# A change to a kernel

A Trainium2 kernel in raw Bass for eight cores. Each change is traced through the code before it is run; then its result is given, and at the end why.

## The inputs

The reference program's inputs, by name, type and shape, before any split over the cores:

~~~text
L0_attn_x: float32 [4, 4096, 2048]
L0_attn_Wq: float32 [2048, 2048]
L0_attn_Wk: float32 [512, 2048]
L0_attn_Wv: float32 [512, 2048]
L0_attn_Wo: float32 [2048, 2048]
L0_attn_lambda_q1: float32 [64]
L0_attn_lambda_k1: float32 [64]
L0_attn_lambda_q2: float32 [64]
L0_attn_lambda_k2: float32 [64]
L0_attn_ln_w: float32 [128]
L0_ffn_shared_w1: float32 [2, 2048, 1408]
L0_ffn_shared_b1: float32 [2, 1408]
L0_ffn_shared_w2: float32 [2, 1408, 2048]
L0_ffn_shared_b2: float32 [2, 2048]
L0_ffn_routed_w1: float32 [16, 2048, 1408]
L0_ffn_routed_b1: float32 [16, 1408]
L0_ffn_routed_w2: float32 [16, 1408, 2048]
L0_ffn_routed_b2: float32 [16, 2048]
L0_ffn_centroids: float32 [16, 2048]
L0_ffn_bias: float32 [16]
~~~

## The kernel

This version passes the check below. Parts that the changes do not touch are left out, as marked.

~~~python
import math
import contextlib
import numpy as np
import ml_dtypes
import concourse.bass as bass
import concourse.mybir as mybir
from concourse.bass_utils import run_bass_kernel_spmd
F32 = mybir.dt.float32
BF16 = mybir.dt.bfloat16
I32 = mybir.dt.int32
AF = mybir.ActivationFunctionType
ALU = mybir.AluOpType
AX = mybir.AxisListType
P = 128
D = 2048
T = 4096
OWN = 2048
DFF = 1408
NRE = 16
NSH = 2
# ... lines 21 to 27 left out
TS = 256
NT = 47
# ... lines 30 to 37 stand in the diff
    xseq = nc.dram_tensor("xseq", [T, D], F32, kind="ExternalInput").ap()
    wqT = nc.dram_tensor("wqT", [D, D], F32, kind="ExternalInput").ap()
    wkT = nc.dram_tensor("wkT", [D, 512], F32, kind="ExternalInput").ap()
# ... lines 41 to 50 left out
    ident_in = nc.dram_tensor("ident", [P, P], BF16, kind="ExternalInput").ap()
# ... lines 52 to 54 left out
    tile_in = nc.dram_tensor("tileno", [P, NT], F32, kind="ExternalInput").ap()
    exp_in = nc.dram_tensor("expno", [P, NRE], F32, kind="ExternalInput").ap()
    row1_in = nc.dram_tensor("row1", [P, FC], F32, kind="ExternalInput").ap()
# ... lines 58 to 75 stand in the diff
    passing = []
    def passing_sem(name):
        passing.append(nc.alloc_semaphore(name=name))
        return passing[-1]
    def glob(name, shape, dt=F32):
        return es.enter_context(nc.sbuf_tensor(name, shape, dt))
    ident = glob("g_ident", [P, P], BF16)
# ... lines 83 to 195 left out
    s_slot0 = sem("slots_zeroed")
    s_acc0 = sem("sums_zeroed")
# ... lines 198 to 286 left out
            def to_fm(n):
                G = n // 2
                for part in range(2):
                    eng.wait_ge(s_tr[part], n + 1)
                    if n % 2 == 1 and G >= 2:
                        eng.wait_ge(s_vmm, 2 * (G - 1))
                    eng.tensor_copy(
                        out=xf4[:, xf_place(n), 8 * part:8 * part + 8, :],
                        in_=psT[part].ap().rearrange("p (c f) -> p c f", f=128),
                    ).then_inc(s_ev[part], 1)
# ... lines 297 to 306 left out
            def transposes(n):
                eng.wait_ge(s_xln, n + 1)
                for part in range(2):
                    if n >= 1:
                        eng.wait_ge(s_ev[part], n)
                    for c in range(8):
                        ins = eng.transpose(
                            out=psT[part][:, c * 128:(c + 1) * 128],
                            in_=xln[:, (8 * part + c) * 128:(8 * part + c + 1) * 128],
                            identity=ident[:])
                    ins.then_inc(s_tr[part], 1)
# ... lines 318 to 395 left out
    s2 = lambda name, shape, dt=F32: es2.enter_context(nc.sbuf_tensor(name, shape, dt))
# ... lines 397 to 400 left out
    qb = [s2(f"p2_q{i}", [P, 512], BF16) for i in range(NQB)]
    pb = [s2(f"p2_p{i}", [P, 1024], BF16) for i in range(4)]
    dif = s2("p2_dif", [P, 1024])
# ... lines 404 to 409 stand in the diff
    lrms = s2("p2_lrms", [P, 8])
    rrms = s2("p2_rrms", [P, 8])
    ysb = s2("p2_ysb", [P, D])
# ... lines 413 to 416 left out
    rsy = s2("p2_rsy", [P, 1])
    S_ps = p2t("p2_s", [P, 2048])
    pv_ps = p2t("p2_pv", [P, 1536])
# ... lines 420 to 425 stand in the diff
    s_msk = sem("masked")
# ... lines 427 to 454 left out
    NU = 64
    first_step = [0]
    first_mask = [0]
    for U in range(NU):
# ... lines 459 to 465 left out
    with nc.Block("ph2") as blk:
# ... lines 467 to 470 left out
        def wo_chunk(U):
            w = U - WO_LAG
# ... lines 473 to 478 stand in the diff
            for U in range(NU):
                upto = PIECES1 + (NPIECE - PIECES1) * first_step[U + 1] // first_step[NU]
                eng.wait_ge(s_exp, first_step[U] + 1)
# ... lines 482 to 492 stand in the diff
                eng.wait_ge(s_qst[i], 16 * 16)
# ... lines 494 to 496 left out
                              in_=q_scr[u, :, g * 512:(g + 1) * 512]).then_inc(s_q[U % NQB], 16)
# ... lines 498 to 508 stand in the diff
                    tile += 1
# ... lines 510 to 512 left out
            while tile < 16:
                eng.wait_ge(s_xm, tile + 1)
                eng.dma_start(out=xmid_scr[tile], in_=xo[:]).then_inc(s_xmw, 16)
# ... lines 516 to 520 left out
        def p2_tensor(eng):
            def scores(U, j):
# ... lines 523 to 528 left out
                for r in range(2):
                    for slot, i0, col in STEPS[U // 16][j][0]:
                        width = 512 - 128 * i0
                        at = (n % 2) * 1024 + r * 512 + col
# ... lines 533 to 560 left out
            def transposes(m):
                eng.wait_ge(s_abf, m + 1)
                if wo_done[0] > 0:
                    eng.wait_ge(s_yev, wo_done[0])
                for b in range(8):
                    ins = eng.transpose(out=sh_ps.ap().bitcast(BF16)[:, b * 128:(b + 1) * 128],
                                        in_=abf[:, b * 128:(b + 1) * 128], identity=ident[:])
                ins.then_inc(s_trp, 1)
                trp_done[0] = m + 1
# ... lines 570 to 689 left out
            def to_fm(m):
                eng.wait_ge(s_trp, m + 1)
                g = m // 8
                if g >= 2 and m % 8 == 0:
                    eng.wait_ge(s_womm, 16 * (g - 1))
                eng.tensor_copy(out=afm[g % 2][:, (m % 8) * 1024:(m % 8 + 1) * 1024],
                                in_=sh_ps.ap().bitcast(BF16)).then_inc(s_afm, 1)
# ... lines 697 to 766 left out
    s3 = lambda name, shape, dt: es3.enter_context(nc.sbuf_tensor(name, shape, dt))
    b1_sb = s3("p3_b1", [P, NEXP * FC], F32)
    b1t = s3("p3_b1t", [P, NT * FC], F32)
    b2_sb = s3("p3_b2", [NEXP, D], BF16)
    gT = s3("p3_gT", [NEXP, OWN], BF16)
# ... lines 772 to 782 stand in the diff
    idx2 = s3("p3_idx2", [P, NT * 4], I32)
    es3r = contextlib.ExitStack()
    sR = lambda name, shape, dt=F32: es3r.enter_context(nc.sbuf_tensor(name, shape, dt))
# ... lines 786 to 788 left out
    gk = sR("r_gk", [P, 64])
    tokno = sR("r_tokno", [P, 16], I32)
# ... lines 791 to 799 left out
    xfr = [sR(f"r_xf{i}", [P, D], BF16) for i in range(2)]
# ... lines 801 to 812 left out
    m01 = sR("r_m01", [P, 256])
    m23 = sR("r_m23", [P, 256])
# ... lines 815 to 822 left out
    sprod = [sR(f"r_sprod{k}", [P, 256]) for k in range(4)]
# ... lines 824 to 829 stand in the diff
    psT = [pR(f"r_psT{i}", [P, 1024], BF16) for i in range(2)]
# ... lines 831 to 845 left out
    s_rev = sem("r_xf_written")
# ... lines 847 to 849 left out
    s_rv = sem("r_vec_steps")
# ... lines 851 to 862 stand in the diff
            eng.memset(onesb[:], 1.0).then_inc(s_rone, 1)
            eng.memset(gT[:], 1.0).then_inc(s_rone, 1)
            eng.dma_start(out=centT_sb.ap().rearrange("p (c e) -> p c e", c=16),
# ... lines 866 to 878 stand in the diff
                    eng.dma_start(out=step8[:], in_=step_in).then_inc(s_rcs, 16)
                    eng.dma_start(out=tileno[:], in_=tile_in).then_inc(s_rcs, 16)
                    eng.dma_start(out=expno[:], in_=exp_in).then_inc(s_rcs, 16)
# ... lines 882 to 884 left out
                    eng.dma_start(out=b1_sb[:], in_=b1all).then_inc(s_rcs, 16)
# ... lines 886 to 899 stand in the diff
                eng.activation(out=lnr[:, n:n + 1], in_=m3sb[:, 2 * n + 1:2 * n + 2],
# ... lines 901 to 914 left out
        def r_tensor(eng):
            eng.wait_ge(s_rcg, 32)
            for n in range(16):
                b2 = n % 2
                eng.wait_ge(s_rx2, n + 1)
                for part in range(2):
                    if n >= 1:
                        eng.wait_ge(s_rev, 2 * n - 1 + part)
                    for c in range(8):
                        ins = eng.transpose(
                            out=psT[part][:, c * 128:(c + 1) * 128],
                            in_=x2bf[n % 4][:, (8 * part + c) * 128:(8 * part + c + 1) * 128],
                            identity=ident[:])
# ... lines 928 to 943 left out
            for n in range(16):
                if n > 0:
                    eng.wait_ge(s_rgT, n)
                eng.transpose(out=gt_ps[:], in_=gall[:, n * 16:(n + 1) * 16],
                              identity=ident[:]).then_inc(s_rgt, 1)
        def r_vector(eng):
            for n in range(16):
# ... lines 951 to 958 left out
                if n >= 1:
                    for part in range(2):
# ... lines 961 to 966 stand in the diff
                eng.wait_ge(s_rrs, n + 1)
# ... lines 968 to 970 left out
                eng.tensor_scalar(out=x2bf[buf][:], in0=xmt[buf][:],
                                  scalar1=m3sb[:, 2 * n:2 * n + 1], scalar2=r3sb[:, n:n + 1],
                                  op0=ALU.subtract, op1=ALU.mult).then_inc(s_rx2, 1)
# ... lines 974 to 979 stand in the diff
            def by_tile(t):
                return t.ap().rearrange("p (i e) -> p i e", e=16)
# ... lines 982 to 991 left out
            eng.tensor_scalar(out=score[:], in0=score[:], scalar1=1.0, scalar2=None,
                              op0=ALU.add).then_inc(s_rv, 1)
# ... lines 994 to 1124 left out
            eng.tensor_tensor(out=idx1.ap().rearrange("p (j c) -> p j c", c=FC),
                              in0=trow1.ap().unsqueeze(2).broadcast_to([P, NT, FC]),
                              in1=row1.ap().unsqueeze(1).broadcast_to([P, NT, FC]),
                              op=ALU.add).then_inc(s_rv, 1)
            eng.tensor_tensor(out=idx2.ap().rearrange("p (j c) -> p j c", c=4),
                              in0=trow2.ap().unsqueeze(2).broadcast_to([P, NT, 4]),
                              in1=row2.ap().unsqueeze(1).broadcast_to([P, NT, 4]),
                              op=ALU.add).then_inc(s_rv, 1)
            for k in range(4):
                eng.tensor_tensor(out=by_tile(gprod[k]), in0=by_tile(sel[k]),
                                  in1=over_e(gk.ap()[:, 16 * k:16 * k + 16]),
                                  op=ALU.mult).then_inc(s_rv, 1)
            n += 6
            eng.wait_ge(s_rv, n)
            eng.tensor_tensor(out=m01[:], in0=gprod[0][:], in1=gprod[1][:],
                              op=ALU.add).then_inc(s_rv, 1)
            eng.tensor_tensor(out=m23[:], in0=gprod[2][:], in1=gprod[3][:],
# ... lines 1142 to 1152 stand in the diff
            for c in range(FC):
                eng.tensor_tensor(out=tprod[c % 2].ap().rearrange("p (j e) -> p j e", e=16),
                                  in0=toh.ap().rearrange("p (j e) -> p j e", e=16),
                                  in1=b1v[:, :, c].unsqueeze(1).broadcast_to([P, NT, 16]),
                                  op=ALU.mult).then_inc(s_rv, 1)
                n += 1
                eng.wait_ge(s_rv, n)
                eng.reduce_sum(out=b1tv[:, :, c],
                               in_=tprod[c % 2].ap().rearrange("p (j e) -> p j e", e=16),
                               axis=AX.X).then_inc(s_rv, 1)
# ... lines 1163 to 1173 left out
    es3r.close()
    es3m = contextlib.ExitStack()
# ... lines 1176 to 1182 stand in the diff
    sost = sM("m_sost", [P, 2 * 512])
    bnz = [sM(f"m_bnz{i}", [P, 24]) for i in range(2)]
    mvz = [sM(f"m_mvz{i}", [P, 2]) for i in range(2)]
    vez = [sM(f"m_vez{i}", [P, 1]) for i in range(2)]
# ... lines 1187 to 1207 stand in the diff
    def last_w2(q):
        if q < 4:
            return w2.ap()[:, q * FC * 512:(q + 1) * FC * 512]
        at = (2 * FC * 512 if q < 6 else 0) + (q % 2) * FC * 512
        return w1.ap()[:, at:at + FC * 512]
    jobs = [("s", 0)] + [("r", j) for j in range(NT)] + [("s", 1)]
    h_at, y_at, w1_at, w2_at = {}, {}, {}, {}
# ... lines 1215 to 1219 left out
        kind, b = job
        h_at[job], y_at[job] = nh, ny
# ... lines 1222 to 1233 left out
    routed_h = h_at["s", 1]
    block_h = routed_h + 4 * FC
# ... lines 1236 to 1248 stand in the diff
    s_w1g = [sem(f"m_w1_gathered{i}") for i in range(FC)]
    s_w2g = [sem(f"m_w2_gathered{i}") for i in range(4)]
    s_h = sem("m_h")
    s_relu = sem("m_relu")
    s_y = sem("m_y")
    s_yevS = sem("m_y_evicted_first")
    s_yevR = sem("m_y_evicted")
    s_sos = [sem(f"m_sums_set{i}") for i in range(2)]
    s_yadd = [sem(f"m_y_added{i}") for i in range(2)]
    s_zlg = sem("m_sum_loaded0")
    s_xlg = sem("m_res_loaded0")
    s_zl = [sem(f"m_sum_loaded{i}") for i in (1, 2)]
    s_xl = [sem(f"m_res_loaded{i}") for i in (1, 2)]
# ... lines 1262 to 1264 left out
    s_mh = sem("m_minus_half")
# ... lines 1266 to 1271 stand in the diff
            last_w1 = eng.alloc_register("last_w1")
            last_row2 = eng.alloc_register("last_w2")
            eng.reg_mov(last_slot, NSLOT - 1)
            eng.reg_mov(last_tok, OWN - 1)
# ... lines 1276 to 1297 stand in the diff
                        eng.wait_ge(s_yadd[0], 16 * j)
                        eng.wait_ge(s_yadd[1], 16 * j)
# ... lines 1300 to 1307 stand in the diff
                job = ("r", j)
                for c in range(FC):
                    s, fills, free = w1_at[job, c]
                    eng.wait_ge(s_h, free)
                    eng.indirect_dma_start(
                        out=w1[:, c * 2048:(c + 1) * 2048], out_offset=None,
                        in_=w1in, in_offset=bass.IndirectOffsetOnAxis(
# ... lines 1315 to 1320 stand in the diff
                        out=w2[:, q * FC * 512:(q + 1) * FC * 512], out_offset=None,
                        in_=w2s, in_offset=bass.IndirectOffsetOnAxis(
# ... lines 1323 to 1330 stand in the diff
                    add_rows(j - 1)
            add_rows(NT - 1)
            for th in range(2):
                eng.wait_ge(s_yadd[th], 16 * NT)
            def load(f):
                if f > 0:
                    eng.wait_ge(s_out[0], 16 * f)
                eng.dma_start(out=xb[0], in_=xmid_scr[f]).then_inc(s_xlg, 16)
                eng.dma_start(out=zb[0], in_=acc_scr[f * P:(f + 1) * P, :]).then_inc(s_zlg, 16)
# ... lines 1340 to 1342 left out
            for n, f in enumerate(finish):
# ... lines 1344 to 1347 left out
                eng.dma_start(out=yout[f * P:(f + 1) * P, :], in_=zb[place[f]]).then_inc(
# ... lines 1349 to 1352 left out
            eng.wait_ge(s_out[0], 128)
            for i in (1, 2):
                eng.wait_ge(s_out[i], 64)
        def m_sync(eng):
            def shared_w1(b, ch):
                s, fills, free = w1_at[("s", b), ch]
                if free:
# ... lines 1360 to 1412 stand in the diff
            for q in (4, 5):
                eng.dma_start(out=last_w2(q), in_=w2_rows(q)).then_inc(s_w2l[q - 4], 16)
# ... lines 1415 to 1417 left out
                shared_w1(1, ch)
# ... lines 1419 to 1438 stand in the diff
                    eng.wait_ge(s_x2T, 32)
                for ch in range(2 * FC):
                    s, fills, free = w1_at[("s", b), ch]
                    eng.wait_ge(s_w1[s], 16 * (fills + 1))
                    for half in range(2):
                        if n >= 2:
                            eng.wait_ge(s_relu, n - 1)
                        for dc in range(16):
# ... lines 1447 to 1459 stand in the diff
                for ch in range(2 * FC):
                    at = ch * 512 + (tt % 4) * 128
                    ins = eng.matmul(
                        out=out, lhsT=hT[tt // 4][:, at:at + 128],
# ... lines 1464 to 1469 stand in the diff
            for dq in range(4):
                for q in range(2 * dq, 2 * dq + 2):
                    s, fills, free = w2_at[("s", 0), q]
                    eng.wait_ge(s_w2[s], 16 * (fills + 1))
                for tt in range(8):
# ... lines 1475 to 1485 stand in the diff
                    eng.wait_ge(s_relu, n - 1)
# ... lines 1487 to 1497 stand in the diff
                        y_bank_free(m)
                        for ch in range(FC):
# ... lines 1500 to 1506 stand in the diff
                        ins.then_inc(s_y, 1)
# ... lines 1508 to 1510 left out
            for tt in range(8):
                for dq in range(4):
                    if tt == 0:
                        for q in range(2 * dq, 2 * dq + 2):
                            if q < 4:
                                s, fills, free = w2_at[("s", 1), q]
                                eng.wait_ge(s_w2[s], 16 * (fills + 1))
# ... lines 1518 to 1521 left out
        def m_scalar(eng):
            def block_relu(b):
                n = h_at["s", b]
                for ch in range(2 * FC):
                    for half in range(2):
                        eng.wait_ge(s_h, n + 1)
                        eng.activation(out=hT[half][:, ch * 512:(ch + 1) * 512],
                                       in_=h_ps[n % 2][:], func=AF.Relu,
                                       bias=b1_sb[:, NRE * FC + ch:NRE * FC + ch + 1]).then_inc(s_relu, 1)
                        n += 1
            block_relu(0)
            for k in range(32):
                tile = k % 8
                eng.wait_ge(s_y, k + 1)
# ... lines 1536 to 1543 stand in the diff
                    eng.wait_ge(s_h, n + 1)
                    eng.activation(out=hTa[:, ch * TS:(ch + 1) * TS],
                                   in_=h_ps[n % 2][:, 0:TS], func=AF.Relu,
# ... lines 1547 to 1577 stand in the diff
            st = 0
            for n, f in enumerate(finish):
# ... lines 1580 to 1582 left out
                eng.wait_ge(s_zlg if f < 8 else s_zl[f % 2], loaded)
                eng.wait_ge(s_xlg if f < 8 else s_xl[f % 2], loaded)
                eng.scalar_tensor_tensor(out=z, in0=x, scalar=r3sb[:, f:f + 1], in1=z,
                                         op0=ALU.mult, op1=ALU.add).then_inc(s_zst, 1)
                st += 1
                eng.wait_ge(s_zst, st)
                for dq in range(4):
# ... lines 1590 to 1596 stand in the diff
                        eng.wait_ge(s_yevR, m - 32)
                    ins = eng.bn_stats(out=bnz[b][:, 6 * dq:6 * dq + 6], in_=zq)
# ... lines 1599 to 1606 left out
                eng.tensor_scalar(out=vez[b][:], in0=mvz[b][:, 1:2], scalar1=EPS, scalar2=None,
                                  op0=ALU.add).then_inc(s_zmv, 1)
                eng.wait_ge(s_zrs, n + 1)
                eng.tensor_scalar(out=z, in0=z, scalar1=mvz[b][:, 0:1], scalar2=rsz[b][:],
                                  op0=ALU.subtract, op1=ALU.mult).then_inc(s_zst, 1)
# ... lines 1612 to 1623 left out
def _host_inputs(inputs):
# ... lines 1625 to 1638 left out
    w2 = np.concatenate([inputs["L0_ffn_routed_w2"], inputs["L0_ffn_shared_w2"]], 0)
# ... lines 1640 to 1647 left out
    d["lnwbc"] = np.ascontiguousarray(
        np.broadcast_to(inputs["L0_attn_ln_w"][None, :], (P, VD))).astype(f32)
# ... lines 1650 to 1658 stand in the diff
    row = np.arange(P, dtype=f32)[:, None]
    d["rev"] = np.broadcast_to(np.arange(NRE, 0, -1, dtype=f32)[None, :], (P, NRE)).copy()
# ... lines 1661 to 1694 left out
~~~

## The check

Each version is built for the chip and then run in the instruction-level simulator with its race detector on. The run must end, and the outputs must be finite and agree with the reference within bounds. A version can fail by a data race, a semaphore race, a deadlock, NaN or inf, wrong values, a read of memory that it has not written, or a refusal by the build. The simulator fills memory that was never written with NaN and refuses most reads of bytes that still belong to an earlier tile.

## Change 1, to the kernel above

~~~diff
--- before.py
+++ after.py
@@ -30,8 +30,6 @@
 NSLOT = NT * TS
 FC = DFF // P
 FAR = 1000000.0
-XW = D // 2
-XP = XW + NRE + 1
 BLK = 1024
 def build_program():
     nc = bass.Bass("TRN2", target_bir_lowering=False)
@@ -58,18 +56,16 @@
     row2_in = nc.dram_tensor("row2", [P, 4], F32, kind="ExternalInput").ap()
     mask_in = nc.dram_tensor("mask", [P, 2 * P], BF16, kind="ExternalInput").ap()
     tok_in = nc.dram_tensor("tokno", [P, 16], I32, kind="ExternalInput").ap()
-    zrows = nc.dram_tensor("zrows", [TS, XP], I32, kind="ExternalInput").ap()
-    zacc = nc.dram_tensor("zacc", [P, D], F32, kind="ExternalInput").ap()
+    slots_in = nc.dram_tensor("noslots", [P, 4 * NT], I32, kind="ExternalInput").ap()
     yout = nc.dram_tensor("yout", [OWN, D], F32, kind="ExternalOutput").ap()
     q_scr = nc.dram_tensor("q_scr", [NPAIR, P, OWN], BF16, kind="Internal").ap()
     xmid_scr = nc.dram_tensor("xmid_scr", [16, P, D], F32, kind="Internal").ap()
     w1s = nc.dram_tensor("w1s", [NSH * FC * P, 2048], BF16, kind="Internal").ap()
     w2s = nc.dram_tensor("w2s", [NEXP * 4 * P, FC * 512], BF16, kind="Internal").ap()
-    x2_scr = nc.dram_tensor("x2_scr", [OWN, XP], I32, kind="Internal").ap()
-    xs_scr = nc.dram_tensor("xs_scr", [NSLOT, XP], I32, kind="Internal").ap()
+    x2_scr = nc.dram_tensor("x2_scr", [OWN, D], BF16, kind="Internal").ap()
+    x2t_scr = nc.dram_tensor("x2t_scr", [8, P, D], BF16, kind="Internal").ap()
+    slot_scr = nc.dram_tensor("slot_scr", [NSLOT, 2], I32, kind="Internal").ap()
     acc_scr = nc.dram_tensor("acc_scr", [OWN, D], F32, kind="Internal").ap()
-    x2_rows = x2_scr.bitcast(BF16)[:, 0:D]
-    xs_rows = xs_scr.bitcast(BF16)[:, 0:D]
     es = contextlib.ExitStack()
     def sem(name):
         return es.enter_context(nc.semaphore(name))
@@ -404,6 +400,7 @@
     junk = s2("p2_junk", [P, 1024], BF16)
     abf = s2("p2_abf", [P, 1024], BF16)
     mask = s2("p2_mask", [P, 256], BF16)
+    zero = s2("p2_zero", [P, 1024])
     rden = s2("p2_rden", [P, 8])
     rneg = s2("p2_rneg", [P, 8])
     ssq = s2("p2_ssq", [P, 8])
@@ -420,6 +417,7 @@
     sh_ps = p2t("p2_sh", [P, 512])
     s_wo = sem("wo_weights")
     s_mask = sem("mask_loaded")
+    s_zero = sem("zeros")
     s_q = [sem(f"q_loaded{i}") for i in range(NQB)]
     s_qk = sem("scores")
     s_exp = sem("exps")
@@ -473,6 +471,8 @@
             return w if w >= 0 else None
         def p2_gpsimd(eng):
             nc.clear_and_free_semaphores(passing)
+            eng.memset(zero[:], 0.0).then_inc(s_zero, 1)
+            eng.wait_ge(s_exp, 1)
             eng.dma_start(out=wo_sb.ap().rearrange("p (c f) -> p c f", c=16),
                           in_=woT.rearrange("(c p) f -> p c f", p=P)).then_inc(s_wo, 16)
             n = PIECES1
@@ -482,11 +482,6 @@
                 while n < upto:
                     cast_piece(eng, n)
                     n += 1
-                for j in range(NT * U // NU, NT * (U + 1) // NU):
-                    eng.dma_start(out=xs_scr[j * TS:(j + 1) * TS, :], in_=zrows).then_inc(s_slot0, 16)
-                if U < 8:
-                    eng.dma_start(out=acc_scr[BLK + U * P:BLK + (U + 1) * P, :],
-                                  in_=zacc).then_inc(s_acc0, 16)
         def p2_sync(eng):
             eng.dma_start(out=mask[:], in_=mask_in).then_inc(s_mask, 16)
             for i in range(4):
@@ -498,11 +493,22 @@
             for U in range(NQB):
                 load_q(U)
             eng.dma_start(out=xo[:], in_=xseq[0:P, :]).then_inc(s_xo, 16)
+            eng.dma_start(out=slot_scr.rearrange("(p n) w -> p (n w)", p=P),
+                          in_=slots_in).then_inc(s_slot0, 16)
             tile = 0
             for U in range(NU):
                 if U + NQB < NU:
                     eng.wait_ge(s_qk, first_step[U + 1])
                     load_q(U + NQB)
+                if U == 0:
+                    eng.wait_ge(s_zero, 1)
+                if U % 4 == 0:
+                    for half in range(2):
+                        i = BLK // P + U // 8
+                        eng.dma_start(
+                            out=acc_scr[i * P + U % 8 * 16:i * P + U % 8 * 16 + 64,
+                                        half * 1024:(half + 1) * 1024],
+                            in_=zero[0:64, :]).then_inc(s_acc0, 16)
                 if U >= WO_LAG + 5 and (U - WO_LAG - 5) % 4 == 0:
                     eng.wait_ge(s_xm, tile + 1)
                     eng.dma_start(out=xmid_scr[tile], in_=xo[:]).then_inc(s_xmw, 16)
@@ -772,11 +778,8 @@
     nmr = s3("p3_nmr", [P, 16], F32)
     m3sb = s3("p3_m3", [P, 32], F32)
     r3sb = s3("p3_r3", [P, 16], F32)
-    texp = s3("p3_texp", [P, NT], F32)
-    expno = s3("p3_expno", [P, NRE], F32)
-    pay = s3("p3_pay", [P, 16 * (NRE + 1)], I32)
-    gate_t = s3("p3_gate", [P, 2 * NT], F32)
-    tok_t = s3("p3_tok", [P, 2 * NT], I32)
+    pay = s3("p3_pay", [P, 128], I32)
+    tab = s3("p3_tab", [P, 4 * NT], I32)
     x2T = s3("p3_x2T", [P, 16 * BLK], BF16)
     sidx = s3("p3_sidx", [P, 64], I32)
     idx1 = s3("p3_idx1", [P, NT * FC], I32)
@@ -824,6 +827,8 @@
     past = sR("r_past", [P, NT * 16])
     again = sR("r_again", [P, NT])
     toh = sR("r_toh", [P, NT * 16])
+    texp = sR("r_texp", [P, NT])
+    expno = sR("r_expno", [P, NRE])
     trow1 = sR("r_trow1", [P, NT])
     trow2 = sR("r_trow2", [P, NT])
     tprod = [sR(f"r_tprod{i}", [P, NT * 16]) for i in range(2)]
@@ -851,12 +856,12 @@
     s_rpk = sem("r_picked")
     s_rcum = sem("r_counts")
     s_rgat = sem("r_gates")
-    s_rpay = sem("r_gates_stored")
+    s_rx2t = [sem(f"r_transposed_stored{i}") for i in range(2)]
     s_rgt = sem("r_gate_transposed")
     s_rgT = sem("r_gT_written")
     def transposed(n):
         if n < 8:
-            return x2T.ap().rearrange("p (c t) -> p c t", c=16)[:, :, n * P:(n + 1) * P]
+            return x2T.ap().rearrange("p (s c t) -> p s c t", s=8, c=16)[:, n]
         return xfr[n % 2].ap().rearrange("p (c t) -> p c t", c=16)
     with nc.Block("ph3r") as blk:
         def r_gpsimd(eng):
@@ -866,13 +871,18 @@
                           in_=centT.rearrange("(c p) e -> p c e", p=P)).then_inc(s_rcg, 16)
             eng.dma_start(out=b2_sb[:], in_=b2all).then_inc(s_rcg, 16)
         def r_sync(eng):
+            def store_transposed(n):
+                eng.wait_ge(s_rev, 2 * n + 2)
+                eng.dma_start(out=x2t_scr[n - 8], in_=xfr[n % 2][:]).then_inc(s_rx2t[n % 2], 16)
             for n in range(16):
                 if n >= 4:
                     eng.wait_ge(s_rx2, n - 3)
                 eng.dma_start(out=xmt[n % 4][:], in_=xmid_scr[n]).then_inc(s_rxm[n % 4], 16)
                 if n >= 4:
-                    eng.dma_start(out=x2_rows[(n - 4) * P:(n - 3) * P, :],
+                    eng.dma_start(out=x2_scr[(n - 4) * P:(n - 3) * P, :],
                                   in_=x2bf[n % 4][:]).then_inc(s_rx2s[n % 4], 16)
+                if n >= 10:
+                    store_transposed(n - 2)
                 if n == 3:
                     eng.dma_start(out=bias_sb[:], in_=biasbc).then_inc(s_rcs, 16)
                     eng.dma_start(out=rev[:], in_=rev_in).then_inc(s_rcs, 16)
@@ -886,14 +896,14 @@
                     eng.dma_start(out=tokno[:], in_=tok_in).then_inc(s_rcs, 16)
             for n in range(12, 16):
                 eng.wait_ge(s_rx2, n + 1)
-                eng.dma_start(out=x2_rows[n * P:(n + 1) * P, :],
+                eng.dma_start(out=x2_scr[n * P:(n + 1) * P, :],
                               in_=x2bf[n % 4][:]).then_inc(s_rx2s[n % 4], 16)
-            eng.wait_ge(s_rgat, 1)
-            eng.dma_start(out=x2_scr.rearrange("(i p) w -> p i w", p=P)[:, :, XW:XP],
-                          in_=pay.ap().rearrange("p (i w) -> p i w", i=16)).then_inc(s_rpay, 16)
+            for n in range(14, 16):
+                store_transposed(n)
             for i in range(4):
                 eng.wait_ge(s_rx2s[i], 64)
-            eng.wait_ge(s_rpay, 16)
+            for i in range(2):
+                eng.wait_ge(s_rx2t[i], 64)
         def r_scalar(eng):
             for n in range(16):
                 eng.wait_ge(s_rst, n + 1)
@@ -961,6 +971,8 @@
                         eng.wait_ge(s_rtr, 2 * (n - 1) + part + 1)
                         if n >= 3:
                             eng.wait_ge(s_rlg, n - 2)
+                        if n >= 11:
+                            eng.wait_ge(s_rx2t[(n - 1) % 2], 16 * ((n - 9) // 2))
                         eng.tensor_copy(
                             out=transposed(n - 1)[:, 8 * part:8 * part + 8, :],
                             in_=psT[part].ap().rearrange("p (c t) -> p c t", c=8)).then_inc(s_rev, 1)
@@ -974,6 +986,7 @@
             for part in range(2):
                 eng.wait_ge(s_rtr, 31 + part)
                 eng.wait_ge(s_rlg, 14)
+                eng.wait_ge(s_rx2t[1], 48)
                 eng.tensor_copy(
                     out=transposed(15)[:, 8 * part:8 * part + 8, :],
                     in_=psT[part].ap().rearrange("p (c t) -> p c t", c=8)).then_inc(s_rev, 1)
@@ -1142,11 +1155,11 @@
                               op=ALU.add).then_inc(s_rv, 1)
             n += 2
             eng.wait_ge(s_rv, n)
-            eng.tensor_copy(out=pay.ap().rearrange("p (i w) -> p i w", i=16)[:, :, NRE],
-                            in_=tokno[:])
-            eng.tensor_tensor(
-                out=pay.ap().bitcast(F32).rearrange("p (i w) -> p i w", i=16)[:, :, 0:NRE],
-                in0=by_tile(m01), in1=by_tile(m23), op=ALU.add)
+            pay3 = pay.ap().rearrange("p (k i w) -> p k i w", k=4, w=2)
+            eng.tensor_copy(out=pay3[:, :, :, 1],
+                            in_=tokno.ap().unsqueeze(1).broadcast_to([P, 4, 16]))
+            eng.tensor_copy(out=pay.ap().bitcast(F32).rearrange("p (n w) -> p n w", w=2)[:, :, 0],
+                            in_=gk[:])
             eng.tensor_tensor(out=gall[:], in0=m01[:], in1=m23[:], op=ALU.add).then_inc(s_rgat, 1)
             b1v = b1_sb.ap()[:, 0:NRE * FC].rearrange("p (e c) -> p e c", c=FC)
             b1tv = b1t.ap().rearrange("p (j c) -> p j c", c=FC)
@@ -1176,7 +1189,7 @@
     sM = lambda name, shape, dt=F32: es3m.enter_context(nc.sbuf_tensor(name, shape, dt))
     pM = lambda name, shape, dt=F32: es3m.enter_context(nc.psum_tensor(name, shape, dt))
     regB = sM("m_regB", [P, 3 * 16 * TS], BF16)
-    regC = sM("m_regC", [P, 4 * XP])
+    regC = sM("m_regC", [P, 2 * D])
     w1 = sM("m_w1", [P, FC * 2048], BF16)
     w2 = sM("m_w2", [P, 4 * FC * 512], BF16)
     hTa = sM("m_hT", [P, 2 * FC * 512], BF16)
@@ -1187,21 +1200,27 @@
     rsz = [sM(f"m_rsz{i}", [P, 1]) for i in range(2)]
     mhalf = sM("m_mhalf", [P, 1])
     h_ps = [pM(f"m_h{i}", [P, 512]) for i in range(2)]
-    y_ps = [pM(f"m_y{i}", [P, 512]) for i in range(4)]
+    YB = 4
+    y_ps = [pM(f"m_y{i}", [P, 512]) for i in range(YB)]
+    t_ps = [pM(f"m_t{i}", [P, 1024], BF16) for i in range(2)]
     hT = [hTa.ap(), regB.ap()[:, 0:2 * FC * 512]]
-    x3 = x2T.ap().rearrange("p (c t) -> p c t", c=16)
+    x4 = x2T.ap().rearrange("p (s c t) -> p s c t", s=8, c=16)
     def tile_x(j):
-        if j < 3:
-            return x2T.ap()[:, j * 16 * TS:(j + 1) * 16 * TS]
-        return regB.ap()[:, (j % 3) * 16 * TS:(j % 3 + 1) * 16 * TS]
-    ysb = [regC.ap()[:, i * D:(i + 1) * D] for i in range(2)]
-    xrow = [regC.ap().bitcast(I32)[:, i * XP:(i + 1) * XP] for i in range(4)]
-    TABW = 2 * NT * (NRE + 1)
-    tab = regC.ap()[:, 0:TABW].rearrange("p (n w) -> p n w", n=2 * NT)
-    tabprod = regC.ap()[:, TABW:TABW + 2 * NT * NRE].rearrange("p (n e) -> p n e", e=NRE)
-    tabexp = regC.ap()[:, TABW + 2 * NT * NRE:TABW + 3 * NT * NRE].rearrange(
-        "p (j e) -> p j e", e=NRE)
+        at = x2T.ap()[:, 0:16 * TS] if j == 0 else regB.ap()[:, (j % 2) * 16 * TS:(j % 2 + 1) * 16 * TS]
+        return at.rearrange("p (c t) -> p c t", c=16)
+    def tile_rows(j, th):
+        if j == 0:
+            return regC.ap().bitcast(BF16)[:, th * D:(th + 1) * D]
+        return regB.ap()[:, 32 * TS + th * D:32 * TS + (th + 1) * D]
+    gate_of = tab.ap().bitcast(F32)
     x2f = x2T.ap().bitcast(F32)
+    ysb = [regC.ap()[:, i * D:(i + 1) * D] for i in range(2)] + [
+        x2f[:, i * D:(i + 1) * D] for i in range(4)]
+    def y_pair(j):
+        return 0 if j >= NT - 2 else j % 3
+    y_before = [max([i for i in range(j) if y_pair(i) == y_pair(j)], default=None)
+                for j in range(NT)]
+    y_last = max(j for j in range(NT) if y_pair(j) > 0)
     zb = [ysb[0], x2f[:, 0:D], x2f[:, 2 * D:3 * D]]
     xb = [ysb[1], x2f[:, D:2 * D], x2f[:, 3 * D:4 * D]]
     W1RING = 5
@@ -1236,13 +1255,13 @@
     finish = [0, 1, 2, 3, 4, 8, 5, 9, 10, 6, 11, 12, 7, 13, 14, 15]
     place = {f: 0 if f < 8 else 1 + f % 2 for f in finish}
     use = {f: f if f < 8 else (f - 8) // 2 for f in finish}
-    s_xrl = [sem(f"m_row_loaded{i}") for i in range(4)]
-    s_sct = [sem(f"m_row_scattered{i}") for i in range(4)]
+    s_sct = sem("m_slots_scattered")
     s_tab = sem("m_table_loaded")
-    s_tprod = sem("m_table_gates")
-    s_gate = sem("m_slot_gates")
+    s_rows0 = sem("m_rows_filled")
+    s_xg = [sem(f"m_rows_gathered{i}") for i in range(2)]
+    s_xtr = sem("m_rows_transposed")
+    s_xT = sem("m_tile_written")
     s_x2T = sem("m_block_loaded")
-    s_xT = [sem(f"m_tile_loaded{i}") for i in range(3)]
     s_w1 = [sem(f"m_w1_loaded{i}") for i in range(FC)]
     s_w2 = [sem(f"m_w2_loaded{i}") for i in range(4)]
     s_w2l = [sem(f"m_w2_last{i}") for i in range(4)]
@@ -1266,6 +1285,15 @@
     s_zo = sem("m_out_ready")
     s_out = [sem(f"m_out_stored{i}") for i in range(3)]
     with nc.Block("ph3m") as blk:
+        def w2_rows(q):
+            row = ((NRE + q % 2) * 4 + q // 2) * P
+            return w2s[row:row + P, :]
+        def load_w2(eng, b, q):
+            s, fills, free = w2_at[("s", b), q]
+            if free:
+                eng.wait_ge(s_y, free)
+            eng.dma_start(out=w2[:, s * FC * 512:(s + 1) * FC * 512],
+                          in_=w2_rows(q)).then_inc(s_w2[s], 16)
         def m_gpsimd(eng):
             last_slot = eng.alloc_register("last_slot")
             last_tok = eng.alloc_register("last_tok")
@@ -1276,22 +1304,29 @@
             eng.reg_mov(last_w1, NRE * FC * P - 1)
             eng.reg_mov(last_row2, NRE * 4 * P - 1)
             eng.memset(mhalf[:], -0.5).then_inc(s_mh, 1)
-            eng.wait_ge(s_slot0, 16 * NT)
-            for i in range(2):
-                eng.dma_start(out=xrow[i], in_=x2_scr[i * P:(i + 1) * P, :]).then_inc(s_xrl[i], 16)
-            for i in range(16):
-                eng.wait_ge(s_xrl[i % 4], 16 * (i // 4 + 1))
-                for k in range(4):
-                    eng.indirect_dma_start(
-                        out=xs_scr, out_offset=bass.IndirectOffsetOnAxis(
-                            ap=sidx[:, 16 * k + i:16 * k + i + 1], axis=0),
-                        in_=xrow[i % 4], in_offset=None,
-                        bounds_check=last_slot, oob_is_err=False).then_inc(s_sct[i % 4], 16)
-                if i + 2 < 16:
-                    if i >= 2:
-                        eng.wait_ge(s_sct[(i + 2) % 4], 64 * ((i + 2) // 4))
-                    eng.dma_start(out=xrow[(i + 2) % 4],
-                                  in_=x2_scr[(i + 2) * P:(i + 3) * P, :]).then_inc(s_xrl[(i + 2) % 4], 16)
+            eng.wait_ge(s_slot0, 16)
+            for n in range(64):
+                eng.indirect_dma_start(
+                    out=slot_scr, out_offset=bass.IndirectOffsetOnAxis(ap=sidx[:, n:n + 1], axis=0),
+                    in_=pay[:, 2 * n:2 * n + 2], in_offset=None,
+                    bounds_check=last_slot, oob_is_err=False).then_inc(s_sct, 16)
+            eng.memset(tile_rows(0, 0), 0.0)
+            eng.memset(tile_rows(0, 1), 0.0)
+            eng.memset(regB[:, 2 * FC * 512:48 * TS], 0.0).then_inc(s_rows0, 1)
+            def gather_rows(j, th):
+                if j == 1:
+                    eng.wait_ge(s_xtr, 4)
+                elif j > 1:
+                    eng.wait_ge(s_xtr, 4 * (j - 1) + 2 * th + 2)
+                eng.indirect_dma_start(
+                    out=tile_rows(j, th), out_offset=None,
+                    in_=x2_scr, in_offset=bass.IndirectOffsetOnAxis(
+                        ap=tab[:, 4 * j + 2 * th + 1:4 * j + 2 * th + 2], axis=0),
+                    bounds_check=last_tok, oob_is_err=False).then_inc(s_xg[th], 16)
+            eng.wait_ge(s_tab, 16)
+            eng.wait_ge(s_rows0, 1)
+            for th in range(2):
+                gather_rows(0, th)
             def add_rows(j):
                 for th in range(2):
                     if j > 0:
@@ -1300,8 +1335,8 @@
                     eng.wait_ge(s_yevR, 8 * j + 7 + th)
                     eng.indirect_dma_start(
                         out=acc_scr, out_offset=bass.IndirectOffsetOnAxis(
-                            ap=tok_t[:, 2 * j + th:2 * j + th + 1], axis=0),
-                        in_=ysb[th], in_offset=None, bounds_check=last_tok, oob_is_err=False,
+                            ap=tab[:, 4 * j + 2 * th + 1:4 * j + 2 * th + 2], axis=0),
+                        in_=ysb[2 * y_pair(j) + th], in_offset=None, bounds_check=last_tok, oob_is_err=False,
                         compute_op=ALU.add).then_inc(s_yadd[th], 16)
             eng.wait_ge(s_cast, 16 * 4 * NRE)
             for j in range(NT):
@@ -1315,6 +1350,8 @@
                             ap=idx1[:, j * FC + c:j * FC + c + 1], axis=0),
                         bounds_check=last_w1, oob_is_err=False).then_inc(s_w1g[s], 16)
                 for q in range(4):
+                    if q % 2 == 0 and j + 1 < NT:
+                        gather_rows(j + 1, q // 2)
                     s, fills, free = w2_at[job, q]
                     eng.wait_ge(s_y, free)
                     eng.indirect_dma_start(
@@ -1323,8 +1360,7 @@
                             ap=idx2[:, j * 4 + q:j * 4 + q + 1], axis=0),
                         bounds_check=last_row2, oob_is_err=False).then_inc(s_w2g[s], 16)
                 if j == 1:
-                    eng.wait_ge(s_acc0, 128)
-                    eng.wait_ge(s_gate, 1)
+                    eng.wait_ge(s_acc0, 16 * 32)
                     for i in range(2):
                         eng.wait_ge(s_sos[i], 16 * 16)
                 if j > 0:
@@ -1360,53 +1396,24 @@
                     eng.wait_ge(s_h, free)
                 eng.dma_start(out=w1[:, s * 2048:(s + 1) * 2048],
                               in_=w1s[ch * P:(ch + 1) * P, :]).then_inc(s_w1[s], 16)
-            def w2_rows(q):
-                row = ((NRE + q % 2) * 4 + q // 2) * P
-                return w2s[row:row + P, :]
             def shared_w2(b, q):
-                s, fills, free = w2_at[("s", b), q]
-                if free:
-                    eng.wait_ge(s_y, free)
-                eng.dma_start(out=w2[:, s * FC * 512:(s + 1) * FC * 512],
-                              in_=w2_rows(q)).then_inc(s_w2[s], 16)
-            def routed_tokens(j):
-                if j >= 3:
-                    eng.wait_ge(s_y, y_at["r", 0])
-                if j >= 6:
-                    eng.wait_ge(s_h, h_at["r", j - 3] + FC)
-                eng.dma_start_transpose(
-                    out=tile_x(j).rearrange("p (c f) -> p c f", f=TS),
-                    in_=xs_rows[j * TS:(j + 1) * TS, :]).then_inc(s_xT[j % 3], 16)
+                load_w2(eng, b, q)
             eng.wait_ge(s_castS, 16 * 6 * NSH)
             for ch in range(FC):
                 shared_w1(0, ch)
             for q in range(4):
                 shared_w2(0, q)
+            eng.wait_ge(s_sct, 16 * 64)
+            eng.dma_start(out=tab.ap().rearrange("p (n w) -> p n w", w=2),
+                          in_=slot_scr.rearrange("(n p) w -> p n w", p=P)).then_inc(s_tab, 16)
             for ch in range(FC, 2 * FC):
                 shared_w1(0, ch)
-            for i in range(4):
-                eng.wait_ge(s_sct[i], 256)
-            eng.dma_start(out=tab.bitcast(I32), in_=xs_scr.rearrange(
-                "(n p) w -> p n w", p=P)[:, :, XW:XP]).then_inc(s_tab, 16)
-            eng.wait_ge(s_h, h_at["r", 0])
-            for j in range(3):
-                routed_tokens(j)
-            for dq in range(4):
-                for tt in range(8):
-                    n = 8 * dq + tt
-                    eng.wait_ge(s_yevS, n + 1)
-                    eng.dma_start(
-                        out=acc_scr[tt * P:(tt + 1) * P, dq * 512:(dq + 1) * 512],
-                        in_=sost[:, (n % 2) * 512:(n % 2 + 1) * 512]).then_inc(s_sos[n % 2], 16)
-                if dq < 2:
-                    shared_w2(0, 4 + 2 * dq)
-                    shared_w2(0, 5 + 2 * dq)
-            for j in range(3, NT):
-                routed_tokens(j)
-                if j in (6, 7):
-                    eng.dma_start_transpose(
-                        out=x3[:, :, (j - 6) * 512:(j - 5) * 512],
-                        in_=x2_rows[BLK + (j - 6) * 512:BLK + (j - 5) * 512, :]).then_inc(s_x2T, 16)
+            for th in range(2):
+                eng.wait_ge(s_yadd[th], 16 * (y_last + 1))
+            for i in range(2):
+                eng.dma_start(out=x4[:, 4 * i:4 * i + 4].rearrange("p s c t -> p s (c t)"),
+                              in_=x2t_scr[4 * i:4 * i + 4].rearrange("s p f -> p s f"),
+                              ).then_inc(s_x2T, 16)
             for ch in range(W1RING):
                 shared_w1(1, ch)
             eng.wait_ge(s_h, routed_h)
@@ -1419,20 +1426,12 @@
             eng.wait_ge(s_h, block_h)
             for q in (6, 7):
                 eng.dma_start(out=last_w2(q), in_=w2_rows(q)).then_inc(s_w2l[q - 4], 16)
-            for th in range(2):
-                eng.wait_ge(s_yadd[th], 16 * NT)
-            for f in range(8, 16):
-                i = f % 2
-                if f >= 10:
-                    eng.wait_ge(s_out[1 + i], 16 * use[f])
-                eng.dma_start(out=zb[1 + i], in_=acc_scr[f * P:(f + 1) * P, :]).then_inc(s_zl[i], 16)
-                eng.dma_start(out=xb[1 + i], in_=xmid_scr[f]).then_inc(s_xl[i], 16)
         def m_tensor(eng):
             def y_bank_free(m):
-                if m >= 4 and m - 4 < 32:
-                    eng.wait_ge(s_yevS, m - 3)
-                elif m >= 4:
-                    eng.wait_ge(s_yevR, m - 3 - 32)
+                if m >= YB and m - YB < 32:
+                    eng.wait_ge(s_yevS, m - YB + 1)
+                elif m >= YB:
+                    eng.wait_ge(s_yevR, m - YB + 1 - 32)
             def block_h_chunks(b):
                 n = h_at["s", b]
                 if b == 1:
@@ -1447,13 +1446,13 @@
                             ins = eng.matmul(
                                 out=h_ps[n % 2][:],
                                 lhsT=w1[:, s * 2048 + dc * 128:s * 2048 + (dc + 1) * 128],
-                                rhs=x3[:, dc, half * 512:(half + 1) * 512],
+                                rhs=x4[:, 4 * half:4 * half + 4, dc, :],
                                 start=(dc == 0), stop=(dc == 15))
                         ins.then_inc(s_h, 1)
                         n += 1
             def block_y(b, tt, dq, m, w2_of):
                 y_bank_free(m)
-                out = y_ps[m % 4][:]
+                out = y_ps[m % YB][:]
                 tok = b * BLK + tt * 128
                 eng.matmul(out=out, lhsT=gT[:, tok:tok + 128],
                            rhs=b2_sb[:, dq * 512:(dq + 1) * 512], start=True, stop=False)
@@ -1464,6 +1463,17 @@
                         rhs=w2_of(2 * dq + ch // FC)[:, (ch % FC) * 512:(ch % FC + 1) * 512],
                         start=False, stop=(ch == 2 * FC - 1))
                 ins.then_inc(s_y, 1)
+            def transposes(j, th):
+                eng.wait_ge(s_xg[th], 16 * (j + 1))
+                for part in range(2):
+                    n = 4 * j + 2 * th + part
+                    if n >= 2:
+                        eng.wait_ge(s_xT, n - 1)
+                    for c in range(8):
+                        at = (8 * part + c) * 128
+                        ins = eng.transpose(out=t_ps[part][:, c * 128:(c + 1) * 128],
+                                            in_=tile_rows(j, th)[:, at:at + 128], identity=ident[:])
+                    ins.then_inc(s_xtr, 1)
             block_h_chunks(0)
             eng.wait_ge(s_relu, h_at["r", 0])
             m = 0
@@ -1475,11 +1485,13 @@
                     block_y(0, tt, dq, m, lambda q: w2.ap()[
                         :, (q % 4) * FC * 512:(q % 4 + 1) * FC * 512])
                     m += 1
+                if dq >= 2:
+                    transposes(0, dq - 2)
             for j in range(NT):
                 job = ("r", j)
                 n = h_at[job]
                 xs = tile_x(j)
-                eng.wait_ge(s_xT[j % 3], 16 * (j // 3 + 1))
+                eng.wait_ge(s_xT, 4 * j + 4)
                 for ch in range(FC):
                     s, fills, free = w1_at[job, ch]
                     eng.wait_ge(s_w1g[s], 16 * (fills + 1))
@@ -1487,11 +1499,13 @@
                     for dc in range(16):
                         ins = eng.matmul(out=h_ps[n % 2][:, 0:TS],
                                          lhsT=w1[:, s * 2048 + dc * 128:s * 2048 + (dc + 1) * 128],
-                                         rhs=xs[:, dc * TS:(dc + 1) * TS],
+                                         rhs=xs[:, dc, :],
                                          start=(dc == 0), stop=(dc == 15))
                     ins.then_inc(s_h, 1)
                     n += 1
                 for dq in range(4):
+                    if dq % 2 == 0 and j + 1 < NT:
+                        transposes(j + 1, dq // 2)
                     s, fills, free = w2_at[job, dq]
                     eng.wait_ge(s_w2g[s], 16 * (fills + 1))
                     for th in range(2):
@@ -1500,7 +1514,7 @@
                             if dq == 0 and th == 0:
                                 eng.wait_ge(s_relu, h_at[job] + ch + 1)
                             ins = eng.matmul(
-                                out=y_ps[m % 4][:],
+                                out=y_ps[m % YB][:],
                                 lhsT=hTa[:, ch * TS + th * 128:ch * TS + (th + 1) * 128],
                                 rhs=w2[:, (s * FC + ch) * 512:(s * FC + ch + 1) * 512],
                                 start=(ch == 0), stop=(ch == FC - 1))
@@ -1536,8 +1550,15 @@
                 if k >= 2:
                     eng.wait_ge(s_sos[k % 2], 16 * (k // 2))
                 eng.activation(out=sost[:, (k % 2) * 512:(k % 2 + 1) * 512],
-                               in_=y_ps[k % 4][:], func=AF.Identity,
+                               in_=y_ps[k % YB][:], func=AF.Identity,
                                bias=nmr[:, tile:tile + 1]).then_inc(s_yevS, 1)
+                eng.wait_ge(s_yevS, k + 1)
+                eng.dma_start(
+                    out=acc_scr[tile * P:(tile + 1) * P, k // 8 * 512:(k // 8 + 1) * 512],
+                    in_=sost[:, (k % 2) * 512:(k % 2 + 1) * 512]).then_inc(s_sos[k % 2], 16)
+                if k in (7, 15):
+                    load_w2(eng, 0, 4 + k // 8 * 2)
+                    load_w2(eng, 0, 5 + k // 8 * 2)
             for j in range(NT):
                 n = h_at["r", j]
                 for ch in range(FC):
@@ -1547,31 +1568,35 @@
                                    bias=b1t[:, j * FC + ch:j * FC + ch + 1]).then_inc(s_relu, 1)
                     n += 1
             block_relu(1)
+            for th in range(2):
+                eng.wait_ge(s_yadd[th], 16 * NT)
+            for f in range(8, 16):
+                i = f % 2
+                if f >= 10:
+                    eng.wait_ge(s_out[1 + i], 16 * use[f])
+                eng.dma_start(out=zb[1 + i], in_=acc_scr[f * P:(f + 1) * P, :]).then_inc(s_zl[i], 16)
+                eng.dma_start(out=xb[1 + i], in_=xmid_scr[f]).then_inc(s_xl[i], 16)
         def m_vector(eng):
-            eng.wait_ge(s_tab, 16)
-            eng.tensor_tensor(out=tabexp, in0=texp.ap().unsqueeze(2).broadcast_to([P, NT, NRE]),
-                              in1=expno.ap().unsqueeze(1).broadcast_to([P, NT, NRE]),
-                              op=ALU.is_equal).then_inc(s_tprod, 1)
-            eng.wait_ge(s_tprod, 1)
-            eng.tensor_tensor(
-                out=tabprod.rearrange("p (j t) e -> p j t e", t=2),
-                in0=tab[:, :, 0:NRE].rearrange("p (j t) e -> p j t e", t=2),
-                in1=tabexp.unsqueeze(2).broadcast_to([P, NT, 2, NRE]),
-                op=ALU.mult).then_inc(s_tprod, 1)
-            eng.tensor_copy(out=tok_t[:], in_=tab.bitcast(I32)[:, :, NRE])
-            eng.wait_ge(s_tprod, 2)
-            eng.reduce_sum(out=gate_t[:], in_=tabprod, axis=AX.X).then_inc(s_gate, 1)
-            eng.wait_ge(s_gate, 1)
+            def to_fm(j, th):
+                for part in range(2):
+                    eng.wait_ge(s_xtr, 4 * j + 2 * th + part + 1)
+                    eng.tensor_copy(
+                        out=tile_x(j)[:, 8 * part:8 * part + 8, th * 128:(th + 1) * 128],
+                        in_=t_ps[part].ap().rearrange("p (c t) -> p c t", c=8)).then_inc(s_xT, 1)
+            for th in range(2):
+                to_fm(0, th)
             for j in range(NT):
                 m = y_at["r", j]
                 for dq in range(4):
+                    if dq % 2 == 0 and j + 1 < NT:
+                        to_fm(j + 1, dq // 2)
                     for th in range(2):
                         eng.wait_ge(s_y, m + 1)
-                        if dq == 0 and j > 0:
-                            eng.wait_ge(s_yadd[th], 16 * j)
-                        eng.tensor_scalar(out=ysb[th][:, dq * 512:(dq + 1) * 512],
-                                          in0=y_ps[m % 4][:],
-                                          scalar1=gate_t[:, 2 * j + th:2 * j + th + 1],
+                        if dq == 0 and y_before[j] is not None:
+                            eng.wait_ge(s_yadd[th], 16 * (y_before[j] + 1))
+                        eng.tensor_scalar(out=ysb[2 * y_pair(j) + th][:, dq * 512:(dq + 1) * 512],
+                                          in0=y_ps[m % YB][:],
+                                          scalar1=gate_of[:, 4 * j + 2 * th:4 * j + 2 * th + 1],
                                           scalar2=None, op0=ALU.mult).then_inc(s_yevR, 1)
                         m += 1
             m = y_at["s", 1]
@@ -1590,7 +1615,7 @@
                     zq = z[:, dq * 512:(dq + 1) * 512]
                     if f >= 8:
                         eng.wait_ge(s_y, m + 1)
-                        eng.scalar_tensor_tensor(out=zq, in0=y_ps[m % 4][:],
+                        eng.scalar_tensor_tensor(out=zq, in0=y_ps[m % YB][:],
                                                  scalar=nmr[:, f:f + 1], in1=zq, op0=ALU.add,
                                                  op1=ALU.add).then_inc(s_yevR, 1)
                         m += 1
@@ -1650,9 +1675,8 @@
     d["lamvec"] = np.concatenate(
         [inputs["L0_attn_lambda_q1"], inputs["L0_attn_lambda_k1"],
          inputs["L0_attn_lambda_q2"], inputs["L0_attn_lambda_k2"]]).reshape(1, 256).astype(f32)
-    d["zrows"] = np.zeros((TS, XP), dtype=np.int32)
-    d["zrows"][:, XP - 1] = int(FAR)
-    d["zacc"] = np.zeros((P, D), dtype=f32)
+    d["noslots"] = np.zeros((P, 4 * NT), dtype=np.int32)
+    d["noslots"][:, 1::2] = int(FAR)
     d["tokno"] = (np.arange(P)[:, None] + P * np.arange(16)[None, :]).astype(np.int32)
     d["ident"] = np.eye(P, dtype=bf16)
     d["upper"] = np.triu(np.ones((P, P), f32), 1).astype(bf16)
~~~

### Trace

1. The hunks in the diff's order.
 - Constants `XW`, `XP` go. DRAM `zrows`, `zacc`, `xs_scr` go; `noslots`, `x2t_scr`, `slot_scr` come, and `x2_scr` becomes [2048, 2048] BF16.
 - Phase 2: new SBUF `zero` [P,1024] F32 (4 KiB), `s_zero`, a memset on gpsimd, a wait on `s_exp`; the zeroing of `acc_scr` moves to sync and now reads `zero`.
 - Phase 3r: `pay` [P,128], `tab` [P,188]; `texp`, `expno` move to the router stack; `x2T` is laid out (s c t); stores of `xfr` under `s_rx2t`; `pay` holds gate and token.
 - Phase 3m: `regC` is 2*D, `t_ps` added, row gathers, PE transposes, `to_fm`, three `ysb` pairs, new semaphores; sum stores and two w2 loads move to scalar, late loads too.
 - Host: `noslots`.

2. Zeroing coverage. `i = BLK // P + U // 8`, rows `i*128 + U % 8 * 16` for 64 rows, at U%4==0. U=0: rows 1024..1087; U=4: 1088..1151; U=32: i=12, rows 1536..1599; U=60: i=15, rows 1984..2047. Two halves each make 32 DMAs, and `s_acc0` is awaited at 16*32. The counts agree.

3. Who writes `zero` first: the memset, `s_zero` 1, awaited at U==0 on sync. Could `s_exp` before the wo load make a cycle? The first exp needs scores, and those need q and k, not wo. It closes on the printed lines.

4. When does the last reader of `zero` end? Each DMA reads `zero[0:64, :]` and signals only `s_acc0`. The printed waits on `s_acc0` are one: `eng.wait_ge(s_acc0, 16 * 32)` in `m_gpsimd` at j==1. The old source was DRAM `zacc`, so a late wait cost nothing in SBUF. Now `zero` belongs to `es2`, and phase 3 allocates over its bytes (`x2T` alone is 32 KiB, `w1` and `w2` about 44 KiB each). Phase 3r writes tensors such as `gT`, `x2T`, `xmt` before any wait on `s_acc0`. The tail of `p2_sync` is partly left out, but those lines are unchanged and a count of 512 on `s_acc0` could not stand there before.

5. Does something else order those reads? The later `xmid_scr` stores on the same queue signal `s_xmw`. The Trainium skill's DMA page says completion is not FIFO per issuing engine, and only the full count on a DMA's own semaphore shows that its data landed. A block end synchronises engines; no printed line shows it waiting for DMAs, and the code itself ends `r_sync` with explicit waits on `s_rx2s` and `s_rx2t`. So the reads of `zero` stay unordered against phase 3 writes to the same bytes. In time, U=60 lies well before the end of phase 2, so only an order check would see it.

6. Router stores of `xfr`. Tile m=10 is copied at n=11 with wait 16*((11-9)//2)=16, the store of 8; m=14 at n=15 waits 48, stores 8, 10, 12; m=15 waits `s_rx2t[1]` 48, stores 9, 11, 13. `store_transposed(n)` waits `s_rev` 2n+2, both parts. At n=10 sync waits on tile 8's copy, which vector makes in iteration 9 with `xmt` 9 loaded. No cycle.

7. `pay`: column n=16k+i holds gate at 2n and token at 2n+1; the scatter uses `sidx[:, n]` and `pay[:, 2n:2n+2]`, 64 times, and `tab` waits `s_sct` 1024. `slot_scr` is filled first under `s_slot0` 16. `tab` col 4j+2th is the gate and +1 the token. Unfilled slots carry gate 0 and token 1000000, which the bounds check skips.

8. Row buffers. Skipped rows must be finite: `regC` is memset for tile 0. Tile 1 uses `regB[8192:12288]`; 8192..11263 were written by block 0's relu, and 11264..12287 by the memset (2*11*512=11264). Could gather 1 overwrite `hT[1]` still being read? It waits `s_xtr` 4, raised by `transposes(0,1)` after dq==3, and the tensor page states matmuls complete in program order. Closed. For j=2, th=1 the wait is 4+2+2=8, transposes of tile 1 complete. Good.

9. `t_ps`: n≥2 waits `s_xT` n-1, so the copy of n-2 is done. Banks: 2+4+2=8. `tile_x` alternates `regB` 0..4095 and 4096..8191; the write for j+1 follows transposes placed after h of j, hence after h of j-1.

10. Cycle over tiles: tensor at j, dq 0 needs `s_xg[0]` 16(j+2); gpsimd issues it after waiting `s_xtr` 4j+2, raised in iteration j-1. At the start, tile 0 gathers need `tab`, which needs only first-half w1 and w2 loads ahead on sync. At k=7 scalar's w2 load needs slots 0 and 1 read by dq 0, and s_y 8 is already met. No deadlock found.

11. `ysb` pairs: j=44 has pair 2, j=45 and 46 pair 0; `y_before[46]`=45, and its add is issued in gpsimd's iteration 46 before it needs that tile's y. `y_last`=44, so block 1's `x2T` load waits 16*45. `zb[1]` loads follow `block_relu(1)` and all adds. These close.

12. `rhs=x4[:, 4*half:4*half+4, dc, :]` is [P,4,128], 512 columns, against a flat output of 512; the strides stay within a partition. The skill does not say whether shapes must match beyond the count; nothing printed refuses it.

13. Weighing: deadlock, row fill and values close by count. The open place is step 4, where DMA reads of `zero` cross the end of phase 2 with no wait before other tensors take those bytes. The forecast is a data race there, with doubt over whether the block end or the queue is credited with ordering it.

Verdict before the run: it fails with a data race (chance of passing: 42 in 100).

### Result

The version passed the check. It also gave the right result on a Trainium2 chip.

## Why change 1 passed

A near version failed with a semaphore race:

~~~text
SemaphoreRace: Pool (I-28065) increments semaphore 179:m_rows_gathered1 from 16 to 32 and is not ordered after PE (I-31762)'s wait for it >= 16, which can be met by Pool (I-28034) (incremented it to 16) and also by this update: on hardware the wait may pass after either.
~~~

From that version to this one:

~~~diff
--- before.py
+++ after.py
@@ -1316,5 +1316,5 @@
             def gather_rows(j, th):
                 if j == 1:
-                    eng.wait_ge(s_y, y_at["r", 0])
+                    eng.wait_ge(s_xtr, 4)
                 elif j > 1:
                     eng.wait_ge(s_xtr, 4 * (j - 1) + 2 * th + 2)
~~~

The passing kernel holds at the reuse of `s_xg[1]`. `gather_rows(0, 1)` takes it from 0 to 16 and `gather_rows(1, 1)` from 16 to 32, while `transposes(0, 1)` waits on PE for 16. The second increment must come after that wait or after the increments that the wait counted.

The printed line `eng.wait_ge(s_xtr, 4)` ensures it: the fourth `s_xtr` increment ends `transposes(0, 1)`, behind its wait in PE order. For j > 1, `4 * (j - 1) + 2 * th + 2` likewise names the end of `transposes(j - 1, th)`.

The near version waited on `s_y` for `y_at["r", 0]`, which is 32, the end of block 0. `transposes(0, 0)` runs after dq 2, so that count follows its wait. `transposes(0, 1)` runs after dq 3, so the 32nd `s_y` precedes its wait. This agrees with the message naming `m_rows_gathered1`, not 0.

The message reflects the rule: an update ordered neither after a wait that it could also meet nor after the increments which that wait counted is a race. The Trainium skill's DMA page adds that two DMAs in flight on one semaphore can fill a count together. Harm from the near version on a chip: not run. The old wait did cover the `hT[1]` reads; `s_xtr` 4 covers those too.

The trace in hindsight. Step 5 went wrong over `in_=zero[0:64, :]`, and step 13 and the verdict with it; step 4 only found that no printed wait on `s_acc0` stands before phase 3, which the lines bear out. Step 5 took "not FIFO per issuing engine" as settling the case without counting engines. The same DMA page says each completion increment lands after every earlier write from its SDMA engine, and that a DMA issued from SP or ACT uses the lowest-numbered k engines. The zeroing DMAs have 64 rows on both sides, so k is 16; the `xmid_scr` stores have 128 partitions, so k is 16 as well. With `WO_LAG`, whose value is not printed, at 0 or more, at most 15 of those stores fit inside the U loop, so at least one in `while tile < 16` follows the last zeroing at U=60. Its full `s_xmw` count therefore likely covers the reads of `zero`; the wait on it is not printed. No race was reported there.

Step 8 reached the deciding line but tested only the `hT[1]` bytes. It never asked whether the increment to 32 follows PE's wait for 16, which the printed order inside `transposes` answers: its wait on `s_xg[th]` stands before its `s_xtr` increments. Step 1 also miscounts: `if k in (7, 15)` calls `load_w2` twice each time, so four w2 loads move to scalar, not two.

To carry over. Where a change reuses one DMA semaphore for successive gathers and the consumer waits for each gather's count in turn, check that each later issue waits on something the consumer signals after its own wait on that semaphore, or on the increments that this wait counts, not only on the end of reads of the bytes. Before calling a DMA on the same queue unordered, count the engines of both transfers.
